# A change to a kernel

A Trainium2 kernel in raw Bass. Each change is traced through the code before it is run; then its result is given, and at the end why.

## The inputs

From the reference program:

~~~python
kernel_name = 'mk_gnn_preln_d2_gnn_r8_27dfb2'
~~~

The reference program's inputs, by name, type and shape:

~~~text
x: float32 [6250, 512]
src: int32 [100000]
dst: int32 [100000]
L0_gnn_W_src: float32 [512, 512]
L0_gnn_b_src: float32 [512]
L0_gnn_W_dst: float32 [512, 512]
L0_gnn_b_dst: float32 [512]
L0_gnn_W_val: float32 [512, 512]
L0_gnn_b_val: float32 [512]
L0_gnn_attn_l: float32 [8, 64]
L0_gnn_attn_r: float32 [8, 64]
L1_gnn_W1: float32 [512, 512]
L1_gnn_b1: float32 [512]
L1_gnn_W2: float32 [512, 512]
L1_gnn_b2: float32 [512]
~~~

## The kernel

This version passes the check below. Parts that the changes do not touch are left out, as marked.

~~~python
import numpy as np
import concourse.bass as bass
from concourse import mybir
from contextlib import ExitStack
F32 = mybir.dt.float32
BF16 = mybir.dt.bfloat16
F16 = mybir.dt.float16
I32 = mybir.dt.int32
ALU = mybir.AluOpType
ACT = mybir.ActivationFunctionType
AX = mybir.AxisListType
ds = bass.ds
P = 128
N, E, D, H = 6250, 100000, 512, 8
F = D // H
KC = D // P
TILES = -(-N // P)
NP = TILES * P
LAST = N - (TILES - 1) * P
J = -(-E // P)
EP = J * P
SLOTS = 8
BANKS = 4
HALF = D // 2 + H
AW = D + H
class Cut:
    def __init__(self, chunks):
        self.chunks = chunks
        self.edges = chunks * P
        self.groups = EP // self.edges
        self.slots = SLOTS // chunks
        unroll = 2 * self.slots
# ... lines 33 to 46 stand in the diff
HB = J // JB
EB = 13
EL_BATCHES = 18
# ... lines 50 to 54 left out
NA = -(-TILES // KT)
# ... lines 56 to 60 left out
class Step:
    def __init__(self, k, j, count, inner, turn=None):
        self.k, self.j, self.count, self.inner, self.turn = k, j, count, inner, turn
    def live(self, lag=0):
        return self.inner or 0 <= self.k - lag < self.count
    def past(self, n, lag=0):
        return self.inner or self.k - lag >= n
def pipelined(eng, count, unroll, lag, body, tail=0):
    lo = -(-(lag + unroll) // unroll) * unroll
# ... lines 70 to 79 stand in the diff
    with ctx:
        def sb(name, shape, dt=F32):
            return ctx.enter_context(nc.sbuf_tensor(name, shape, dt))
        def ps(name, shape):
            return ctx.enter_context(nc.psum_tensor(name, shape, F32))
        def sem(name):
            return ctx.enter_context(nc.semaphore(name))
        def dram(name, shape, dt=F32):
            return nc.dram_tensor(name, shape, dt, kind="Internal").ap()
        src_rows = dram("src_rows", [GROUPS, GE], I32)
        dst_rows = dram("dst_rows", [GROUPS, GE], I32)
# ... lines 91 to 96 stand in the diff
        h2_tab = dram("h2_tab", [NP, D])
        h3_tab = dram("h3_tab", [NP, D])
        big = sb("big", [P, TILES * AW])
        edge = sb("edge", [P, 2 * J * H])
        rows_w = sb("rows_w", [P, SLOTS, AW])
        wmat = sb("wmat", [P, KC, D + 2 * H])
# ... lines 103 to 112 left out
        gidx = [sb(f"gidx{c.chunks}", [P, c.blocks], I32) for c in (GAT, GCN)]
# ... lines 114 to 120 left out
        nmr = sb("nmr", [P, 2])
# ... lines 122 to 129 stand in the diff
        dinv = sb("dinv", [P, TILES])
# ... lines 131 to 133 left out
        el_idx = sb("el_idx", [P, 2, EB], I32)
        el_rows = sb("el_rows", [P, 2, EB * H])
# ... lines 136 to 141 stand in the diff
        tail_st = sb("tail_st", [P, 2, H])
        carry = sb("carry", [P, H])
        el = edge[:, 0:J * H].rearrange("p (j h) -> p j h", h=H)
# ... lines 145 to 150 stand in the diff
        dist = eler_hots[:, 4 * P:6 * P].rearrange("p (c n) -> p c n", c=2)
        stat = big[:, TILES * D:TILES * (D + 6)].rearrange("p (t s) -> p t s", s=6)
        ln = small[:, 0:4, :]
        iota_i = small[:, 4:7, :].rearrange("p s t -> p (s t)")[:, 0:P].bitcast(I32)
        W_src_sb = wmat[:, :, 0:D]
        rows = rows_w[:, :, 0:D]
# ... lines 157 to 162 stand in the diff
            def __call__(self, n):
                self.at += n
                assert self.at <= self.ap.shape[1]
                return self.ap[:, self.at - n:self.at]
# ... lines 167 to 174 stand in the diff
        step_of = flat_rows[:, 0:GCN.blocks * P].bitcast(I32)
# ... lines 176 to 180 left out
        part = Region(edge[:, J * H:2 * J * H])
# ... lines 182 to 189 left out
        part = Region(rows_w[:, 2:6, :].rearrange("p s n -> p (s n)"))
        b_f = part(2 * 2 * GE).rearrange("p (b s e) -> p b s e", b=2, s=2)
        part = Region(rows_w[:, 6:8, :].rearrange("p s n -> p (s n)"))
        hot_blk = part(JB * TILES).bitcast(BF16).rearrange("p (b j n) -> p b j n", b=2, j=JB)
        part = Region(rows_w[:, 2:6, :].rearrange("p s n -> p (s n)"))
# ... lines 195 to 197 left out
        part = Region(big[:, :])
# ... lines 199 to 204 left out
        halves = [slice(half * (J // 2), (half + 1) * (J // 2)) for half in range(2)]
        b_i = [part(c.blocks * 2 * c.edges).bitcast(I32).rearrange("p (b s e) -> p b s e", b=c.blocks, s=2)
               for c in (GAT, GCN)]
# ... lines 208 to 215 left out
        tr = [ps("tr0", [P, D]), ps("tr1", [P, D])]
        sm = [ps("sm0", [P, D]), ps("sm1", [P, D])]
        hist_ps = ps("hist_ps", [P, D])
# ... lines 219 to 224 stand in the diff
        borders_in, bval_in = sem("borders_in"), sem("bval_in")
        dve_setup, folded = sem("dve_setup"), sem("folded")
        x_in = [sem(f"x_in{c}") for c in range(TILES // XL + 1)]
        stat_set, ln_set, std_set, h_set, h_turned, hT_set, eler_set = map(sem, (
# ... lines 229 to 233 left out
        srcdst_in = [sem("srcdst_in0"), sem("srcdst_in1")]
        er_scattered, er_in, w_kept, el_idx_set, sc_idx_set = map(sem, (
            "er_scattered", "er_in", "w_kept", "el_idx_set", "sc_idx_set"))
        el_placed = sem("el_placed")
        w_in = [sem(f"w_in{k}") for k in range(GAT.blocks)]
        dve_prep, pe_prep, hot_set, hot_used, std_deg, er_idx_set, w_exp = map(sem, (
            "dve_prep", "pe_prep", "hot_set", "hot_used", "std_deg", "er_idx_set", "w_exp"))
        w_turned, w_placed, e_set, big_zeroed = map(sem, ("w_turned", "w_placed", "e_set", "big_zeroed"))
# ... lines 242 to 254 stand in the diff
        xr_in = [sem("xr_in0"), sem("xr_in1")]
        x1_kept = [sem("x1_kept0"), sem("x1_kept1")]
        mids = []
        for n in ("gcn1", "gcn2"):
            mids.append(dict(
                w_in=sem(f"{n}_w_in"), y_set=sem(f"{n}_y_set"), h_set=sem(f"{n}_h_set"), turned=sem(f"{n}_turned"),
                hT_set=sem(f"{n}_hT_set"), summed=sem(f"{n}_summed"), tab_set=sem(f"{n}_tab_set"),
                seeded=sem(f"{n}_seeded"), kept=[sem(f"{n}_kept0"), sem(f"{n}_kept1")]))
        b_in = [sem("b1_in"), sem("b2_in")]
        y_set, out_set = sem("y_set"), sem("out_set")
        x1_in = x_in + [sem(f"x1_in{n}") for n in range(len(x_in), OS)]
        x1_before = [16] * len(x_in) + [0] * (OS - len(x_in))
        x1_early_in, out_kept = sem("x1_early_in"), sem("out_kept")
        def slot_total(t, par, per=16):
            return (t - par) * (per // 2) + per
        def all_kept(eng, pair, per=16):
            eng.wait_ge(pair[0], per * ((TILES + 1) // 2))
            eng.wait_ge(pair[1], per * (TILES // 2))
        waits_passed = {eng: sem(f"waits_passed_{eng}") for eng in ("pool", "dve")}
        def wait_alone(name, eng, which, value):
            eng.wait_ge(which, value)
            eng.sem_inc(waits_passed[name], 1)
# ... lines 277 to 279 left out
        prep, pe_steps = [0], [0]
        marks = {}
        @block.vector
        def _(dve):
            def did(ins):
                prep[0] += 1
                ins.then_inc(dve_prep, 1)
                dve.wait_ge(dve_prep, prep[0])
            def issue(ins):
                prep[0] += 1
                ins.then_inc(dve_prep, 1)
# ... lines 291 to 299 left out
            for n, c in enumerate((GAT, GCN)):
# ... lines 301 to 303 left out
                counted, summed = first_i.bitcast(F32), last_i.bitcast(F32)
# ... lines 305 to 308 left out
                did(dve.tensor_copy(row[:, 1, 0:G], first_i))
                did(dve.tensor_copy(row[:, 0, 0:G], last_i))
# ... lines 311 to 316 stand in the diff
                marks[f"groups{n}"] = prep[0]
# ... lines 318 to 332 left out
            for n, c in enumerate((GAT, GCN)):
# ... lines 334 to 341 left out
                cols = stepcols[n][:, :, :]
# ... lines 343 to 348 stand in the diff
                marks[f"slots{n}"] = prep[0]
                turned()
                did(dve.memset(slot_i[n][0:1, 0:LAG], 0))
                for lo in range(0, c.blocks * P, D):
                    hi = min(lo + D, c.blocks * P)
# ... lines 354 to 441 left out
            def pick(s):
# ... lines 443 to 462 left out
                if s.live(3):
                    g, par = s.k - 3, (s.j - 3) % 2
                    dve.wait_ge(el_masked, g + 1)
                    dve.tensor_reduce(edge[:, ds(g * (Q * H) + J0 * H, Q * H)].rearrange("p (q h) -> p q h", h=H),
                                      picked[:, par, :, :, :].rearrange("p q a h -> p q h a"), AX.X, ALU.add).then_inc(el_picked, 1)
            pipelined(dve, PCOLS // Q, 4, 3, pick)
            dve.wait_ge(el_picked, PCOLS // Q)
            blocks = [(n, c, b) for n, c in enumerate((GAT, GCN)) for b in range(c.blocks)]
# ... lines 471 to 482 stand in the diff
                    to_turn(i + 1)
                n_w = min(P, c.steps - b * P)
# ... lines 485 to 491 stand in the diff
            dve.wait_ge(borders_in, 32)
# ... lines 493 to 557 left out
            for b in range(GAT.blocks):
                n_w = min(P, SP - b * P)
                for q in range(4):
                    i = 4 * b + q
                    dve.wait_ge(w_turned, i + 1)
# ... lines 563 to 602 stand in the diff
                    dve.wait_ge(m["turned"], t + 1)
                    if s.past(2, lag):
                        dve.wait_ge(m["summed"], t - 1)
                    dve.tensor_copy(rows[:, 4 + par, :], tr[par][:, :]).then_inc(m["hT_set"], 1)
# ... lines 607 to 613 left out
            def residual(s):
# ... lines 615 to 629 left out
                if s.live(3):
# ... lines 631 to 636 left out
                    dve.tensor_tensor(rstd[:, par:par + 1], small[:, 7, par:par + 1], dinv[:, ds(t, 1)],
                                      ALU.mult).then_inc(x1_rstd, 1)
                    dve.wait_ge(x1_rstd, 2 * t + 2)
                    dve.tensor_scalar(nmr[:, par:par + 1], mv[:, par, 0:1], rstd[:, par:par + 1], -1.0,
                                      ALU.mult, ALU.mult).then_inc(x1_nmr, 1)
# ... lines 642 to 648 stand in the diff
                if s.live():
                    t = s.k
                    dve.scalar_tensor_tensor(acc(t), acc(t), dinv[:, ds(t, 1)], bias[:, :],
                                             ALU.mult, ALU.add).then_inc(mids[1]["y_set"], 1)
# ... lines 653 to 659 stand in the diff
                if s.live():
                    t = s.k + base
                    dve.scalar_tensor_tensor(acc(t), acc(t), dinv[:, ds(t, 1)], bias[:, :],
                                             ALU.mult, ALU.add).then_inc(y_set, 1)
                if s.live(1):
                    t = s.k - 1 + base
                    dve.wait_ge(y_set, t + 1)
# ... lines 667 to 676 stand in the diff
            sp.dma_start(src_rows.rearrange("g e -> (g e)")[0:E].rearrange("(a n) -> a n", a=16),
                         src.rearrange("(a n) -> a n", a=16)).then_inc(edges_kept, 16)
# ... lines 679 to 705 left out
            for c in range(TILES // XL):
# ... lines 707 to 723 stand in the diff
            sp.wait_ge(dve_prep, marks["er_zero"])
            sp.dma_start(er_tab[0:EP, :].rearrange("(p j) h -> p (j h)", j=J),
                         er.rearrange("p j h -> p (j h)")).then_inc(er_zeroed, 16)
# ... lines 727 to 732 stand in the diff
                sp.dma_start(low_all[:, s.j, :], low_tab[ds(s.k * Q, Q), :].rearrange("q n -> (q n)").rearrange(
                    "(a n) -> a n", a=1).broadcast_to([P, Q * P])).then_inc(low_in[s.j], 16)
            pipelined(sp, PCOLS // Q, 4, 0, load_low)
# ... lines 736 to 747 stand in the diff
                    sp.wait_ge(m["tab_set"], t + 1)
                    sp.dma_start(tab[ds(t * P, P), :], rows[:, 6 + par, :]).then_inc(m["kept"][par], 16)
# ... lines 750 to 765 left out
            sp.dma_start(bias[:, :], on_all(b1)).then_inc(b_in[0], 16)
# ... lines 767 to 785 stand in the diff
                t = s.k
                sp.wait_ge(out_set, t + 1)
                sp.dma_start(out[ds(t * P, P), :], acc(t)).then_inc(out_kept, 16)
# ... lines 789 to 801 left out
        def _(pool):
# ... lines 803 to 821 left out
            pool.iota(step_of, pattern=[[1, GCN.blocks * P]], base=0, channel_multiplier=0).then_inc(step_of_set, 1)
            pool.wait_ge(h_set, TILES)
            for n, c in enumerate((GAT, GCN)):
# ... lines 825 to 830 stand in the diff
            pool.wait_ge(el_kept, 16)
            pool.wait_ge(edges_in, 16)
# ... lines 833 to 870 left out
            for b in range(GAT.blocks):
                if b >= 2:
# ... lines 873 to 897 stand in the diff
                    wait_alone("pool", pool, m["tab_set"], t + 1)
                    pool.tensor_tensor(acc(t), rows[:, 6 + par, :], rows[:, 6 + par, :], ALU.add).then_inc(m["seeded"], 1)
            def residual(s):
# ... lines 901 to 908 left out
                seed(mids[0], s, 5)
# ... lines 910 to 921 stand in the diff
# ... lines 922 to 948 left out
            def make_onehots(a):
                per = 2 // a["cut"].chunks
                def pair(s):
# ... lines 952 to 954 left out
                    for c in range(2):
                        act.activation(dist[:, c, :], iota[:, :], ACT.Abs,
                                       bias=a["ndrel"][:, ds(n * 2 + c, 1)]).then_inc(a["dist_set"], 1)
# ... lines 958 to 963 stand in the diff
                        half = s.j // WB
                        batch = s.turn * 2 + (half + 1)
# ... lines 966 to 1010 left out
        def _(pe):
# ... lines 1012 to 1075 left out
            def pick(s):
# ... lines 1077 to 1080 left out
                for q in range(Q):
                    for kt in range(KT):
                        for part in range(3):
                            last = pe.matmul(sum_ps[bank][:, q * NA * H:(q + 1) * NA * H],
                                             src_hot[:, par, kt, q * P:(q + 1) * P], el_parts[:, part, kt::KT, :],
                                             start=(kt == 0 and part == 0), stop=(kt == KT - 1 and part == 2))
                last.then_inc(el_summed, 1)
            pipelined(pe, PCOLS // Q, 4, 0, pick)
            i = 0
# ... lines 1090 to 1096 stand in the diff
                    last.then_inc(pe_prep, 1)
                    i += 1
            for n in range(3):
                pe.wait_ge(dve_prep, marks["ends"][n])
                for i in range(2):
                    last = pe.transpose(misc[0:H, i * P:(i + 1) * P], tail_st[:, i, :], ident[:, :])
# ... lines 1103 to 1106 left out
            for b in range(GAT.blocks):
                pe.wait_ge(w_in[b], 16)
                halves = w_rows[:, b % 2, :].rearrange("p (c e h) -> p c h e", c=2, h=H)
                for q in range(4):
# ... lines 1111 to 1113 left out
                    for n in range(4):
# ... lines 1115 to 1144 stand in the diff
                    if s.live(lag):
                        t, par = s.k - lag, (s.j - lag) % 2
                        pe.wait_ge(m["h_set"], t + 1)
                        if s.past(2, lag):
                            pe.wait_ge(m["hT_set"], t - 1)
                        turn(tr[par], 2 + par, m["turned"])
                    if s.live(lag + 1):
                        t, par = s.k - lag - 1, (s.j - lag - 1) % 2
                        pe.wait_ge(m["hT_set"], t + 1)
                        if s.past(2, lag + 1):
                            pe.wait_ge(m["tab_set"], t - 1)
# ... lines 1156 to 1164 stand in the diff
    import concourse.bacc as bacc
# ... lines 1166 to 1175 left out
~~~

## The check

Each version is built for the chip and then run in the instruction-level simulator with its race detector on. The run must end, and the outputs must be finite and agree with the reference within bounds. A version can fail by a data race, a semaphore race, a deadlock, NaN or inf, wrong values, a read of memory that it has not written, or a refusal by the build. The simulator fills memory that was never written with NaN and refuses most reads of bytes that still belong to an earlier tile. The race detector takes semaphore waits and drains, with what follows from them, as order. Queue order serves between TensorE's matmuls and transposes, except in the row-tile case below; on another engine it does not order a compute instruction's write after an earlier compute instruction's read, whatever the distance. It also counts as data races, when nothing orders them, two engines on one PSUM bank and 32-partition quadrant, reads included; two matmuls from different row tiles of one tiling mode into one bank and quadrant; and two Pool instructions in which different Q7 cores both read or both write the same 16 partitions, the cores being counted from each operand's start partition. A wait on an engine's compute instruction covers its earlier compute instructions. Most reads of SBUF or PSUM bytes last written under another tensor's name are refused, padding included.

## Change 1, to the kernel above

~~~diff
--- before.py
+++ after.py
@@ -33,14 +33,20 @@
         self.steps = -(-(self.groups + TILES - 1) // unroll) * unroll
         self.blocks = -(-self.steps // P)
 GAT, GCN = Cut(2), Cut(1)
+UNITS = J // 2
+RING = {2: 4, 1: 8}
 GE = GAT.edges
 GROUPS = GAT.groups
 SP = GAT.steps
 XL = 8
 OS = 8
-EARLY_X1 = 2 * J * H // D // XL * XL
-IDX = 16
+EARLY_X1 = 20
+IDX = 24
+PER_IDX = IDX // 2
+GPAD = -(-J // IDX) * IDX
 LAG = 2
+OFFS = 8
+MSGS = 3
 PAIRS = 3
 WB = 12
 JB = 17
@@ -70,10 +76,11 @@
     hi = lo + (count - tail - lo) // unroll * unroll
     for k in range(lo):
         body(Step(k, k % unroll, count, False, k // unroll))
-    with eng.Fori(0, (hi - lo) // unroll) as i:
-        for j in range(unroll):
-            body(Step(i * unroll + (lo + j), j, count, True, i + lo // unroll))
-    for k in range(hi, count + lag):
+    if hi > lo:
+        with eng.Fori(0, (hi - lo) // unroll) as i:
+            for j in range(unroll):
+                body(Step(i * unroll + (lo + j), j, count, True, i + lo // unroll))
+    for k in range(max(lo, hi), count + lag):
         body(Step(k, k % unroll, count, False, k // unroll))
 def build(nc, x, src, dst, W_src, b_src, W_dst, b_dst, W_val, b_val, attn_l, attn_r, W1, b1, W2, b2, out):
     ctx = ExitStack()
@@ -91,6 +98,9 @@
         el_tab = dram("el_tab", [NP, H])
         er_tab = dram("er_tab", [EP + NP, H])
         w_tab = dram("w_tab", [GROUPS, GE * H])
+        ends_tab = [dram(f"ends_tab{c.chunks}", [1, UNITS], I32) for c in (GAT, GCN)]
+        need_tab = [dram(f"need_tab{c.chunks}", [c.blocks, P], I32) for c in (GAT, GCN)]
+        slot_tab = [dram(f"slot_tab{c.chunks}", [c.blocks, P], I32) for c in (GAT, GCN)]
         low_tab = dram("low_tab", [PB * P, P], F16)
         v_tab = dram("v_tab", [NP, D])
         x1_tab = dram("x1_tab", [NP, D])
@@ -122,8 +132,11 @@
         epsc = sb("epsc", [P, 1])
         twoc = sb("twoc", [P, 1])
         eler_hots = sb("eler_hots", [P, TILES * 2 * H])
-        src_flat = sb("src_flat", [P, J], I32)
-        src_step = [sb(f"src_step{c.chunks}", [P, c.steps * c.chunks], I32) for c in (GAT, GCN)]
+        src_flat = sb("src_flat", [P, GCN.steps], I32)
+        need_i = [sb(f"need_i{c.chunks}", [P, c.blocks], I32) for c in (GAT, GCN)]
+        slotcol_i = [sb(f"slotcol_i{c.chunks}", [P, c.blocks], I32) for c in (GAT, GCN)]
+        ends_row = sb("ends_row", [1, UNITS + 1], I32)
+        src_group = sb("src_group", [P, GPAD], I32)
         ndrel = [sb(f"ndrel{c.chunks}", [P, c.steps * c.chunks]) for c in (GAT, GCN)]
         slot_i = [sb(f"slot_i{c.chunks}", [1, 8 + c.blocks * P], I32) for c in (GAT, GCN)]
         hist = sb("hist", [P, TILES])
@@ -136,6 +149,9 @@
         sc_rows = sb("sc_rows", [P, SB, H])
         sc_idx = sb("sc_idx", [P, SB], I32)
         row_idx = sb("row_idx", [P, 2, IDX], I32)
+        slot_row = [src_flat[0:1, 0:GAT.steps], src_flat[0:1, 0:GCN.steps]]
+        need_row = [src_flat[0:1, GAT.steps:GAT.steps + GAT.steps // 2],
+                    ndrel[0][0:1, 0:GCN.steps // 2].bitcast(I32)]
         edgecols_i = sb("edgecols_i", [P, 2], I32)
         edgecols = sb("edgecols", [P, 2])
         stepcols = [sb(f"stepcols{c.chunks}", [P, 6, c.blocks]) for c in (GAT, GCN)]
@@ -145,6 +161,9 @@
         top = edge[:, J * H:2 * J * H].rearrange("p (j h) -> p j h", h=H)
         w_step = edge[:, 0:SP * 2 * H].rearrange("p (w q) -> p w q", q=2 * H)
         w_rows = edge[:, SP * 2 * H:SP * 2 * H + 2 * GE * H].rearrange("p (b n) -> p b n", b=2)
+        msgs = edge[:, SP * 2 * H:SP * 2 * H + MSGS * 2 * AW].rearrange("p (m c n) -> p m c n", m=MSGS, n=AW)
+        gcn_ring = edge[:, 0:2 * RING[1] * D].rearrange("p (s n) -> p s n", n=D)
+        early_x1 = edge[:, 2 * RING[1] * D:2 * RING[1] * D + 8 * D].rearrange("p (s n) -> p s n", n=D)
         rden = edge[:, SP * 2 * H + 2 * GE * H:SP * 2 * H + 2 * GE * H + TILES * H].rearrange("p (t h) -> p t h", h=H)
         eler = eler_hots[:, :].rearrange("p (t q) -> p t q", q=2 * H)
         onehot = eler_hots[:, 0:4 * P].rearrange("p (b c n) -> p b c n", b=2, c=2)
@@ -157,6 +176,8 @@
         W_dst_sb = rows[:, 0:KC, :]
         attn_sb = rows[:, KC:KC + 2, :]
         bsd_sb = rows[:, KC + 2:KC + 4, :]
+        def x1_early(t):
+            return early_x1[:, t, :] if t < 8 else rows[:, t - 8, :] if t < 16 else wmat[:, t - 16, 0:D]
         class Region:
             def __init__(self, ap):
                 self.ap, self.at = ap, 0
@@ -167,8 +188,8 @@
         part = Region(edge[:, :])
         fold = part(KC * D).rearrange("p (k n) -> p k n", k=KC)
         bfold = part(2 * D).rearrange("p (s n) -> p s n", s=2)
-        g_i = [[src_step[1][0:1, 0:GAT.groups], src_step[1][0:1, GAT.groups:2 * GAT.groups]],
-               [src_step[0][0:1, 0:GCN.groups], ndrel[0][0:1, 0:GCN.groups].bitcast(I32)]]
+        g_i = [[src_group[0:1, 0:GAT.groups], src_group[0:1, GAT.groups:2 * GAT.groups]],
+               [ndrel[1][0:1, 0:GCN.groups].bitcast(I32), ndrel[0][0:1, 0:GCN.groups].bitcast(I32)]]
         g_row = [part(2 * c.blocks * P)[0:1, :].rearrange("p (s g) -> p s g", s=2) for c in (GAT, GCN)]
         assert part.at <= J * H
         flat_rows = rows_w[:, :, :].rearrange("p s n -> p (s n)")
@@ -219,6 +240,7 @@
         misc = ps("misc", [P, D])
         sum_ps, half_ps = mm + tr, sm + [hist_ps, misc]
         w_ps = [bank[:, 0:WB * 2 * H].rearrange("p (w q) -> p w q", q=2 * H) for bank in (sum_ps[3], half_ps[3])]
+        ends_kept, tabs_kept, tabs_in, chunks_in = map(sem, ("ends_kept", "tabs_kept", "tabs_in", "chunks_in"))
         pad_set, const_set, ident_set, edges_kept, fold_in, edges_in, dst_in = map(sem, (
             "pad_set", "const_set", "ident_set", "edges_kept", "fold_in", "edges_in", "dst_in"))
         firsts_in = [sem("firsts_in0"), sem("firsts_in1")]
@@ -242,13 +264,21 @@
         low_kept, src_hot_set, el_summed, a_hot_set, el_masked, el_picked = map(sem, (
             "low_kept", "src_hot_set", "el_summed", "a_hot_set", "el_masked", "el_picked"))
         low_in = [sem(f"low_in{b}") for b in range(4)]
+        gcn_rows_in = [sem(f"gcn_rows_in{u}") for u in range(RING[1])]
+        gat_rows_in = [sem(f"gat_rows_in{u}") for u in range(RING[2])]
+        w_col_set = sem("w_col_set")
+        idx_in = [sem("idx_in0"), sem("idx_in1")]
+        batches = [len(range(b * PER_IDX, UNITS, 2 * PER_IDX)) for b in range(2)]
         agg = []
-        for n, c in (("gat", 0), ("gcn1", 1), ("gcn2", 1)):
+        for n, (name, c) in enumerate((("gat", 0), ("gcn1", 1), ("gcn2", 1))):
+            units = RING[(GAT, GCN)[c].chunks]
             agg.append(dict(
-                cut=(GAT, GCN)[c], src=src_step[c], ndrel=ndrel[c], slot=slot_i[c],
-                rows_in=[sem(f"{n}_rows_in{u}") for u in range((GAT, GCN)[c].slots)],
-                idx_set=sem(f"{n}_idx_set"), dist_set=sem(f"{n}_dist_set"), onehot_set=sem(f"{n}_onehot_set"),
-                msg_set=sem(f"{n}_msg_set"), step_sum=sem(f"{n}_step_sum"), acc_added=sem(f"{n}_acc_added")))
+                cut=(GAT, GCN)[c], ndrel=ndrel[c], slot=slot_i[c], units=units, freed=1 + c,
+                rows_in=(gat_rows_in, gcn_rows_in)[c], idx_before=[16 * n * batches[b] for b in range(2)],
+                rows_before=[32 * (n == 2) * len(range(u, UNITS, units)) for u in range(units)],
+                rows_ready=sem(f"{name}_rows_ready"), slot_free=sem(f"{name}_slot_free"),
+                dist_set=sem(f"{name}_dist_set"), onehot_set=sem(f"{name}_onehot_set"),
+                msg_set=sem(f"{name}_msg_set"), step_sum=sem(f"{name}_step_sum"), acc_added=sem(f"{name}_acc_added")))
         xb_set, w_ps_set = sem("xb_set"), sem("w_ps_set")
         rden_set, xr_scaled, x1_set, x1_stat, x1_var, x1_std, x1_rstd, x1_nmr = map(sem, (
             "rden_set", "xr_scaled", "x1_set", "x1_stat", "x1_var", "x1_std", "x1_rstd", "x1_nmr"))
@@ -311,6 +341,8 @@
                 did(dve.scalar_tensor_tensor(counted, row[:, 0, 0:G], 1.0, row[:, 1, 0:G], ALU.add, ALU.subtract))
                 did(dve.tensor_tensor_scan(summed, ones[0:1, 0:1].to_broadcast([1, G]), counted, 0.0, ALU.mult, ALU.add))
                 did(dve.tensor_tensor(row[:, 0, 0:G], summed, counted, ALU.subtract))
+                did(dve.tensor_copy(first_i, summed))
+                marks[f"ends{n}"] = prep[0]
                 did(dve.tensor_tensor(summed, row[:, 1, 0:G], row[:, 0, 0:G], ALU.subtract))
                 did(dve.tensor_copy(row[:, 1, 0:1], summed[:, 0:1]))
                 did(dve.tensor_tensor(row[:, 1, 1:G], summed[:, 1:G], summed[:, 0:G - 1], ALU.subtract))
@@ -343,6 +375,14 @@
                 did(dve.tensor_copy(cols[:, 0:2, :], sm[1][:, 0:2 * c.blocks].rearrange("p (b v) -> p v b", v=2)))
                 did(dve.tensor_scalar(gidx[n][:, :], cols[:, 0, :], -1.0, None, ALU.add))
                 marks[f"gidx{n}"] = prep[0]
+                if n == 0:
+                    did(dve.tensor_copy(need_i[n][:, :], cols[:, 0, :]))
+                else:
+                    did(dve.tensor_scalar(need_i[n][:, :], gidx[n][:, :], 1, None, ALU.arith_shift_right))
+                    did(dve.tensor_scalar(need_i[n][:, :], need_i[n][:, :], 1.0, None, ALU.add))
+                did(dve.tensor_scalar(slotcol_i[n][:, :], gidx[n][:, :], (RING[2], 2 * RING[1])[n] - 1, None, ALU.bitwise_and))
+                did(dve.tensor_scalar(slotcol_i[n][:, :], slotcol_i[n][:, :], float((2 * AW, D)[n]), None, ALU.mult))
+                marks[f"slotcol{n}"] = prep[0]
                 did(dve.tensor_tensor(cols[:, 4, :], cols[:, 1, :], stepf[:, 0:c.blocks], ALU.add))
                 did(dve.tensor_scalar(tile0[n][:, :], cols[:, 4, :], float(P), None, ALU.mult))
                 did(dve.tensor_scalar(cols[:, 5, :], cols[:, 4, :], float(TILES - 1), float(AW), ALU.min, ALU.mult))
@@ -471,12 +511,17 @@
             def to_turn(i):
                 n, c, b = blocks[i]
                 if b == 0:
-                    dve.wait_ge(srcdst_in[n], 16 * 2 * c.blocks)
+                    if n == 1:
+                        dve.wait_ge(chunks_in, 32)
+                    dve.wait_ge(srcdst_in[n], 16 * c.blocks)
                 half = b_f[:, i % 2, :, 0:c.edges]
-                issue(dve.tensor_copy(half[:, 0, :], b_i[n][:, b, 0, :]))
+                if n == 1:
+                    issue(dve.tensor_copy(half[:, 0, :], b_i[n][:, b, 0, :]))
                 issue(dve.tensor_scalar(half[:, 1, :], b_i[n][:, b, 1, :], tile0[n][:, b:b + 1], -1.0,
                                         ALU.subtract, ALU.mult))
                 marks[f"block{i}"] = prep[0]
+            dve.wait_ge(ends_kept, 32)
+            issue(dve.memset(src_group[:, GCN.groups:GPAD], 0))
             to_turn(0)
             for i, (n, c, b) in enumerate(blocks):
                 if i + 1 < len(blocks):
@@ -485,7 +530,9 @@
                 turned()
                 got = tr[i % 2][:, 0:2 * c.edges].rearrange("p (s c w) -> p s w c", s=2, c=c.chunks)
                 at = slice(b * P * c.chunks, (b * P + n_w) * c.chunks)
-                issue(dve.tensor_copy(src_step[n][:, at].rearrange("p (w c) -> p w c", c=c.chunks), got[:, 0, 0:n_w, :]))
+                if n == 1:
+                    n_g = min(P, c.groups - b * P)
+                    issue(dve.tensor_copy(src_group[:, b * P:b * P + n_g], tr[i % 2][:, 0:n_g]))
                 issue(dve.tensor_copy(ndrel[n][:, at].rearrange("p (w c) -> p w c", c=c.chunks), got[:, 1, 0:n_w, :]))
             settle()
             marks["tables"] = prep[0]
@@ -563,40 +610,58 @@
                     dve.tensor_copy(w_step[:, b * P:b * P + n_w, 4 * q:4 * q + 4],
                                     tr[i % 2][:, :].rearrange("p (q w) -> p w q", q=4)[:, 0:n_w, :]).then_inc(w_placed, 1)
             dve.wait_ge(w_placed, 4 * GAT.blocks)
-            def aggregate(a, weighted):
-                per = 2 if weighted else 1
-                c, offs = a["cut"], [None]
-                banks = PAIRS if weighted else BANKS
+            def load_offs(a, k):
+                return nc.values_load_multi_w_load_instructions(
+                    a["slot"][0:1, ds(k, OFFS)], engines=(mybir.EngineType.DVE,), min_val=0,
+                    max_val=(TILES - 1) * AW, skip_runtime_bounds_check_because="clamped when the table is made")[1]
+            def aggregate_weighted(a):
+                offs, need, slot = [None], [None], [None]
                 def step(s):
-                    if weighted and s.live():
-                        w, u = s.k, s.j % c.slots
-                        dve.wait_ge(a["rows_in"][u], (w - u) * 8 + 32)
-                        view = rows[:, 2 * u:2 * u + 2, :].rearrange("p c (h f) -> p c h f", f=F)
+                    if s.j % OFFS == 0:
+                        if s.live():
+                            _, need[0] = nc.values_load_multi_w_load_instructions(
+                                need_row[0][:, ds(s.turn * WB + s.j // 2, OFFS // 2)],
+                                engines=(mybir.EngineType.DVE,), min_val=1, max_val=UNITS)
+                            _, slot[0] = nc.values_load_multi_w_load_instructions(
+                                slot_row[0][:, ds(s.k, OFFS)], engines=(mybir.EngineType.DVE,), min_val=0,
+                                max_val=(RING[2] - 1) * 2 * AW, skip_runtime_bounds_check_because="masked when the table is made")
+                        offs[0] = load_offs(a, s.k)
+                    if s.live():
                         weights = w_ps[s.j // WB][:, s.j % WB, :].rearrange("p (c h) -> p c h", c=2)
                         if s.j % WB == 0:
                             dve.wait_ge(w_ps_set, s.turn * 2 + (s.j // WB + 1))
-                        dve.tensor_tensor(view, view, weights.unsqueeze(3).to_broadcast([P, 2, H, F]),
-                                          ALU.mult).then_inc(a["msg_set"], 1)
-                        dve.tensor_copy(rows_w[:, 2 * u:2 * u + 2, D:AW], weights).then_inc(a["msg_set"], 1)
-                    if s.j % BANKS == 0:
-                        _, offs[0] = nc.values_load_multi_w_load_instructions(
-                            a["slot"][0:1, ds(s.k, BANKS)], engines=(mybir.EngineType.DVE,), min_val=0,
-                            max_val=(TILES - 1) * AW, skip_runtime_bounds_check_because="clamped when the table is made")
+                        if s.j % 2 == 0:
+                            dve.wait_ge(a["rows_ready"], need[0][s.j % OFFS // 2])
+                        got = flat_rows[:, ds(slot[0][s.j % OFFS], 2 * AW)].rearrange("p (c n) -> p c n", c=2)
+                        dve.tensor_tensor(msgs[:, s.j % MSGS, :, 0:D].rearrange("p c (h f) -> p c h f", f=F),
+                                          got[:, :, 0:D].rearrange("p c (h f) -> p c h f", f=F),
+                                          weights.unsqueeze(3).to_broadcast([P, 2, H, F]), ALU.mult).then_inc(a["msg_set"], 1)
                     if s.live(LAG):
-                        w, bank = s.k - LAG, (s.j - LAG) % banks
+                        w, bank = s.k - LAG, (s.j - LAG) % PAIRS
                         dve.wait_ge(a["step_sum"], w + 1)
                         if s.past(1, LAG):
-                            dve.wait_ge(a["acc_added"], per * w)
-                        o = offs[0][s.j % BANKS]
-                        if weighted:
-                            for half, bank_ps in enumerate((sum_ps[bank], half_ps[bank])):
-                                part = big[:, ds(o + half * (AW // 2), AW // 2)]
-                                dve.tensor_tensor(part, part, bank_ps[:, 0:AW // 2], ALU.add).then_inc(a["acc_added"], 1)
-                        else:
-                            dve.tensor_tensor(big[:, ds(o, D)], big[:, ds(o, D)], sum_ps[bank][:, :], ALU.add).then_inc(a["acc_added"], 1)
-                pipelined(dve, c.steps, 2 * WB if weighted else 2 * BANKS, LAG, step)
+                            dve.wait_ge(a["acc_added"], 2 * w)
+                        o = offs[0][s.j % OFFS]
+                        for half, bank_ps in enumerate((sum_ps[bank], half_ps[bank])):
+                            part = big[:, ds(o + half * (AW // 2), AW // 2)]
+                            dve.tensor_tensor(part, part, bank_ps[:, 0:AW // 2], ALU.add).then_inc(a["acc_added"], 1)
+                pipelined(dve, SP, 2 * WB, LAG, step)
+            def aggregate(a):
+                offs = [None]
+                def step(s):
+                    if s.j % OFFS == 0:
+                        offs[0] = load_offs(a, s.k)
+                    if s.live(LAG):
+                        w, bank = s.k - LAG, (s.j - LAG) % BANKS
+                        dve.wait_ge(a["step_sum"], w + 1)
+                        if s.past(1, LAG):
+                            dve.wait_ge(a["acc_added"], w)
+                        o = offs[0][s.j % OFFS]
+                        dve.tensor_tensor(big[:, ds(o, D)], big[:, ds(o, D)], sum_ps[bank][:, :], ALU.add).then_inc(a["acc_added"], 1)
+                pipelined(dve, a["cut"].steps, OFFS, LAG, step)
+            dve.wait_ge(tabs_in, 48)
             dve.wait_ge(big_zeroed, 1)
-            aggregate(agg[0], True)
+            aggregate_weighted(agg[0])
             def bank_out(m, s, lag):
                 if s.live(lag):
                     t, par = s.k - lag, (s.j - lag) % 2
@@ -642,7 +707,7 @@
                 bank_out(mids[0], s, 4)
             pipelined(dve, TILES, 2, 4, residual)
             dve.wait_ge(mids[0]["seeded"], TILES)
-            aggregate(agg[1], False)
+            aggregate(agg[1])
             dve.wait_ge(b_in[0], 16)
             dve.wait_ge(agg[1]["acc_added"], GCN.steps)
             def between(s):
@@ -653,7 +718,7 @@
                 bank_out(mids[1], s, 2)
             pipelined(dve, TILES, 2, 2, between)
             dve.wait_ge(mids[1]["seeded"], TILES)
-            aggregate(agg[2], False)
+            aggregate(agg[2])
             dve.wait_ge(b_in[1], 16)
             dve.wait_ge(agg[2]["acc_added"], GCN.steps)
             def finish(s, base, x1):
@@ -667,10 +732,10 @@
                     dve.scalar_tensor_tensor(acc(t), acc(t), 0.0, x1(s.k - 1, (s.j - 1) % OS),
                                              ALU.max, ALU.add).then_inc(out_set, 1)
             dve.wait_ge(x1_early_in, 16 * EARLY_X1)
-            pipelined(dve, EARLY_X1, OS, 1, lambda s: finish(s, 0, lambda k, slot: edge[:, ds(k * D, D)]))
+            pipelined(dve, EARLY_X1, OS, 1, lambda s: finish(s, 0, lambda k, slot: x1_early(k)))
             def loaded(k, slot):
                 dve.wait_ge(x1_in[slot], (k - slot) * (16 // OS) + (16 + x1_before[slot]))
-                return rows[:, slot, :]
+                return gcn_ring[:, slot, :]
             pipelined(dve, TILES - EARLY_X1, OS, 1, lambda s: finish(s, EARLY_X1, loaded))
         @block.sync
         def _(sp):
@@ -707,17 +772,31 @@
                 sp.dma_start(big[:, c * XL * D:(c + 1) * XL * D].rearrange("p (t d) -> p t d", d=D),
                              x[c * XL * P:(c + 1) * XL * P, :].rearrange("(t p) d -> p t d", p=P)).then_inc(x_in[c], 16)
             sp.dma_start(first(TILES - 1)[0:LAST, :], x[(TILES - 1) * P:N, :]).then_inc(x_in[TILES // XL], 16)
-            sp.dma_start(src_flat[:, :], src_rows.rearrange("g e -> (g e)").rearrange("(p j) -> p j", j=J)).then_inc(edges_in, 16)
+            sp.dma_start(src_flat[:, 0:J], src_rows.rearrange("g e -> (g e)").rearrange("(p j) -> p j", j=J)).then_inc(edges_in, 16)
             sp.wait_ge(folded, 10)
             sp.dma_start(wmat[:, :, 0:D], W_val.rearrange("(k p) n -> p k n", p=P)).then_inc(wval_in, 16)
             with nc.allow_non_contiguous_dma(reason="single dst at the borders of partitions"):
                 sp.dma_start(edgecols_i[1:P, 0:1], dst_flat[0:P - 1, J - 1:J]).then_inc(borders_in, 16)
                 sp.dma_start(edgecols_i[0:P - 1, 1:2], dst_flat[1:P, 0:1]).then_inc(borders_in, 16)
+                for n in range(2):
+                    sp.wait_ge(dve_prep, marks[f"ends{n}"])
+                    ends = g_i[n][0] if n == 0 else g_i[n][0].rearrange("a (u two) -> a u two", two=2)[:, :, 1]
+                    sp.dma_start(ends_tab[n], ends).then_inc(ends_kept, 16)
+                for n in range(2):
+                    sp.wait_ge(dve_prep, marks[f"slotcol{n}"])
+                    sp.dma_start(need_tab[n].rearrange("b p -> p b"), need_i[n][:, :]).then_inc(tabs_kept, 16)
+                    sp.dma_start(slot_tab[n].rearrange("b p -> p b"), slotcol_i[n][:, :]).then_inc(tabs_kept, 16)
             def keep_v(s):
                 t, par = s.k, s.j
                 sp.wait_ge(v_set, 2 * t + 2)
                 sp.dma_start(v_tab[ds(t * P, P), :], rows[:, par, :]).then_inc(v_kept[par], 16)
             pipelined(sp, TILES, 2, 0, keep_v)
+            sp.wait_ge(h_set, TILES)
+            src_chunks = src_rows.rearrange("g (c e) -> (g c) e", e=P)
+            whole = GCN.groups // P
+            sp.dma_start(b_i[1][:, 0:whole, 0, :], src_chunks[0:whole * P, :].rearrange(
+                "(b p) e -> p b e", p=P)).then_inc(chunks_in, 16)
+            sp.dma_start(b_i[1][0:GCN.groups - whole * P, whole, 0, :], src_chunks[whole * P:, :]).then_inc(chunks_in, 16)
             sp.wait_ge(eler_set, TILES)
             sp.dma_start(el_tab.rearrange("(t p) h -> p t h", p=P), eler[:, :, 0:H]).then_inc(el_kept, 16)
             sp.dma_start(wmat[:, :, 0:D], W1.rearrange("(k p) n -> p k n", p=P)).then_inc(mids[0]["w_in"], 16)
@@ -727,6 +806,37 @@
             sp.wait_ge(dve_prep, marks["low_T"])
             sp.dma_start(low_tab.rearrange("(b r) n -> r b n", r=P), low_T[:, :, :]).then_inc(low_kept, 16)
             sp.wait_ge(low_kept, 16)
+            def load_tabs(n):
+                steps = (GAT, GCN)[n].steps
+                sp.wait_ge(ends_kept, 32)
+                sp.wait_ge(tabs_kept, 64)
+                sp.dma_start(ends_row[:, 0:UNITS], ends_tab[n]).then_inc(tabs_in, 16)
+                sp.dma_start(slot_row[n], slot_tab[n].rearrange("b p -> (b p)")[0:steps].rearrange(
+                    "(a n) -> a n", a=1)).then_inc(tabs_in, 16)
+                with nc.allow_non_contiguous_dma(reason="the count of every second step"):
+                    sp.dma_start(need_row[n], need_tab[n].rearrange("b p -> (b p)")[0:steps].rearrange(
+                        "(a n two) -> a n two", a=1, two=2)[:, :, 1]).then_inc(tabs_in, 16)
+            def load_idx(at, b):
+                sp.dma_start(row_idx[:, b, :], src_group[:, ds(at, IDX)]).then_inc(idx_in[b], 16)
+            def relay(a, done):
+                units, freed, free = a["units"], a["freed"], [None]
+                def step(s):
+                    g, u = s.k, s.j % units
+                    sp.wait_ge(a["rows_in"][u], (g - u) * (32 // units) + (32 + a["rows_before"][u]))
+                    sp.sem_inc(a["rows_ready"], 1)
+                    if s.j % PER_IDX == 0 and (s.inner or g + PER_IDX < UNITS):
+                        load_idx((s.turn * 2 + (s.j // PER_IDX + 1)) * IDX, (s.j // PER_IDX + 1) % 2)
+                    if s.j % 4 == 0:
+                        lo = freed if not s.inner and g == 0 else 0
+                        n = 4 if s.inner else min(4, UNITS - g)
+                        _, ends = nc.values_load_multi_w_load_instructions(
+                            ends_row[:, ds(g + lo - freed, n - lo)], engines=(mybir.EngineType.SP,), min_val=1,
+                            max_val=a["cut"].steps)
+                        free[0] = (None,) * lo + tuple(ends)
+                    if s.past(freed):
+                        sp.wait_ge(done, free[0][s.j % 4])
+                        sp.sem_inc(a["slot_free"], 1)
+                pipelined(sp, UNITS, 2 * PER_IDX, 0, step)
             def load_low(s):
                 if s.past(4):
                     sp.wait_ge(src_hot_set, (s.k - 3) * KT)
@@ -736,12 +846,18 @@
             sp.wait_ge(er_scattered, 16 * TILES)
             sp.dma_start(er.rearrange("p j h -> p (j h)"),
                          er_tab[0:EP, :].rearrange("(p j) h -> p (j h)", j=J)).then_inc(er_in, 16)
+            sp.wait_ge(dve_prep, marks["tables"])
+            load_idx(0, 0)
+            sp.wait_ge(el_placed, EL_BATCHES)
+            load_tabs(0)
             by_part = w_tab.rearrange("g n -> (g n)").rearrange("(p n) -> p n", p=P)
             for half, at in enumerate(halves):
                 at = slice(at.start * H, at.stop * H)
                 sp.wait_ge(w_exp, half + 1)
                 sp.dma_start(by_part[:, at], edge[:, at]).then_inc(w_kept, 16)
+            relay(agg[0], agg[0]["msg_set"])
             sp.wait_ge(rden_set, 2)
+            load_tabs(1)
             def keep_table(m, tab, s, lag):
                 if s.live(lag):
                     t, par = s.k - lag, (s.j - lag) % 2
@@ -767,19 +883,24 @@
             sp.wait_ge(mids[0]["summed"], TILES)
             sp.dma_start(wmat[:, :, 0:D], W2.rearrange("(k p) n -> p k n", p=P)).then_inc(mids[1]["w_in"], 16)
             all_kept(sp, x1_kept)
-            def fetch_early(s):
-                sp.wait_ge(agg[1]["acc_added"], s.k * 32 + 32)
-                sp.dma_start(edge[:, ds(s.k * D, D)], x1_tab[ds(s.k * P, P), :]).then_inc(x1_early_in, 16)
-            assert 32 * EARLY_X1 <= GCN.steps
-            pipelined(sp, EARLY_X1, 2, 0, fetch_early)
+            sp.wait_ge(tabs_in, 96)
+            load_idx(0, 0)
+            relay(agg[1], agg[1]["step_sum"])
+            for t in range(8):
+                sp.dma_start(x1_early(t), x1_tab[t * P:(t + 1) * P, :]).then_inc(x1_early_in, 16)
             def between(s):
                 keep_table(mids[1], h3_tab, s, 0)
             pipelined(sp, TILES, 2, 0, between)
             sp.wait_ge(mids[1]["y_set"], TILES)
             sp.dma_start(bias[:, :], on_all(b2)).then_inc(b_in[1], 16)
+            load_idx(0, 0)
+            all_kept(sp, mids[1]["kept"])
+            for t in range(8, EARLY_X1):
+                sp.dma_start(x1_early(t), x1_tab[t * P:(t + 1) * P, :]).then_inc(x1_early_in, 16)
+            relay(agg[2], agg[2]["step_sum"])
             sp.wait_ge(agg[2]["acc_added"], GCN.steps)
             def load_x1(k, slot):
-                sp.dma_start(rows[:, slot, :], x1_tab[ds((k + EARLY_X1) * P, P), :]).then_inc(x1_in[slot], 16)
+                sp.dma_start(gcn_ring[:, slot, :], x1_tab[ds((k + EARLY_X1) * P, P), :]).then_inc(x1_in[slot], 16)
             for slot in range(OS):
                 load_x1(slot, slot)
             def keep_early(s):
@@ -825,6 +946,8 @@
                 pool.wait_ge(dve_prep, marks[f"gidx{n}"])
                 for b in range(c.blocks):
                     for s, tab in enumerate((src_rows, dst_rows)):
+                        if s == 0:
+                            continue
                         by_group = tab if c.chunks == 2 else tab.rearrange("g (c e) -> (g c) e", e=c.edges)
                         pool.indirect_dma_start(b_i[n][:, b, s, :], None, by_group,
                                                 bass.IndirectOffsetOnAxis(ap=gidx[n][:, b:b + 1], axis=0)).then_inc(srcdst_in[n], 16)
@@ -873,25 +996,22 @@
                     pool.wait_ge(w_turned, 4 * (b - 1))
                 pool.indirect_dma_start(w_rows[:, b % 2, :], None, w_tab,
                                         bass.IndirectOffsetOnAxis(ap=gidx[0][:, b:b + 1], axis=0)).then_inc(w_in[b], 16)
-            def gather(tab, a):
-                c = a["cut"]
-                per = IDX // c.chunks
+            def gather(tab, a, ring):
                 def step(s):
-                    w, u, b = s.k, s.j % c.slots, s.j // per
-                    if s.past(c.slots):
-                        wait_alone("pool", pool, a["step_sum"], w - c.slots + 1)
-                    if s.j % per == 0:
-                        pool.tensor_copy(row_idx[:, b, :], a["src"][:, ds(w * c.chunks, IDX)]).then_inc(a["idx_set"], 1)
-                        wait_alone("pool", pool, a["idx_set"], s.turn * 2 + (b + 1))
-                    for i in range(c.chunks):
-                        slot, n = u * c.chunks + i, (s.j % per) * c.chunks + i
+                    g, u, b = s.k, s.j % a["units"], s.j // PER_IDX
+                    if s.past(a["units"]):
+                        wait_alone("pool", pool, a["slot_free"], g - a["units"] + 1)
+                    if s.j % PER_IDX == 0:
+                        wait_alone("pool", pool, idx_in[b], s.turn * 16 + (16 + a["idx_before"][b]))
+                    for i in range(2):
+                        n = s.j % PER_IDX * 2 + i
                         pool.indirect_dma_start(
-                            rows[:, slot, :], None, tab,
+                            ring[:, 2 * u + i, :], None, tab,
                             bass.IndirectOffsetOnAxis(ap=row_idx[:, b, n:n + 1], axis=0)).then_inc(a["rows_in"][u], 16)
-                pipelined(pool, c.steps, 2 * per, 0, step)
+                pipelined(pool, UNITS, 2 * PER_IDX, 0, step)
             pool.wait_ge(dve_prep, marks["tables"])
             all_kept(pool, v_kept)
-            gather(v_tab, agg[0])
+            gather(v_tab, agg[0], rows)
             def seed(m, s, lag):
                 if s.live(lag):
                     t, par = s.k - lag, (s.j - lag) % 2
@@ -910,12 +1030,14 @@
             pipelined(pool, TILES, 2, 5, residual)
             all_kept(pool, mids[0]["kept"])
             all_kept(pool, x1_kept)
-            gather(h2_tab, agg[1])
+            pool.wait_ge(mids[0]["seeded"], TILES)
+            gather(h2_tab, agg[1], gcn_ring)
             def between(s):
                 seed(mids[1], s, 3)
             pipelined(pool, TILES, 2, 3, between)
             all_kept(pool, mids[1]["kept"])
-            gather(h3_tab, agg[2])
+            pool.wait_ge(mids[1]["seeded"], TILES)
+            gather(h3_tab, agg[2], gcn_ring)
         @block.scalar
         def _(act):
             act.wait_ge(const_set, 9)
@@ -958,6 +1080,9 @@
                     act.wait_ge(a["dist_set"], 2 * n + 2)
                     if s.past(2):
                         act.wait_ge(a["step_sum"], per * (n - 1))
+                    if per == 1:
+                        act.activation(msgs[:, s.j % MSGS, :, D:AW], w_step[:, ds(n, 1), :].rearrange("p w (c h) -> p (w c) h", c=2),
+                                       ACT.Copy).then_inc(w_col_set, 1)
                     act.activation(onehot[:, s.j % 2, :, :], dist[:, :, :], ACT.Relu,
                                    bias=ones[:, 0:1], scale=-1.0).then_inc(a["onehot_set"], 1)
                     if per == 1 and s.j % WB == 2:
@@ -1090,7 +1215,7 @@
             for c in (GAT, GCN):
                 for b in range(c.blocks):
                     pe.wait_ge(dve_prep, marks[f"block{i}"])
-                    for s in range(2):
+                    for s in range(1 if c.chunks == 2 else 0, 2):
                         for h in range(c.chunks):
                             last = pe.transpose(tr[i % 2][:, (c.chunks * s + h) * P:(c.chunks * s + h + 1) * P],
                                                 b_f[:, i % 2, s, h * P:(h + 1) * P], ident[:, :])
@@ -1115,30 +1240,41 @@
                         c, h = divmod(4 * q + n, H)
                         last = pe.transpose(tr[i % 2][:, n * P:(n + 1) * P], halves[:, c, h, :], ident[:, :])
                     last.then_inc(w_turned, 1)
-            def aggregate(a, weighted):
-                c = a["cut"]
-                per, banks = (2, PAIRS) if weighted else (1, BANKS)
+            def aggregate_weighted(a):
                 def step(s):
-                    w, u, bank = s.k, s.j % c.slots, s.j % banks
-                    if weighted:
-                        pe.wait_ge(a["onehot_set"], w + 1)
-                        pe.wait_ge(a["msg_set"], 2 * w + 2)
-                        hots = [onehot[:, s.j % 2, n, :] for n in range(2)]
-                    else:
-                        pe.wait_ge(a["onehot_set"], s.turn * (c.slots // 2) + (s.j // 2 + 1))
-                        pe.wait_ge(a["rows_in"][u], (w - u) * 2 + 16)
-                        hots = [onehot[:, s.j // 2 % 2, s.j % 2, :]]
-                    if s.past(banks):
-                        pe.wait_ge(a["acc_added"], per * (w - banks + 1))
-                    halves = ((sum_ps[bank], 0, AW // 2), (half_ps[bank], AW // 2, AW)) if weighted else ((sum_ps[bank], 0, D),)
-                    for n, hot in enumerate(hots):
-                        for bank_ps, lo, hi in halves:
-                            last = pe.matmul(bank_ps[:, 0:hi - lo], hot, rows_w[:, c.chunks * u + n, lo:hi],
-                                             start=(n == 0), stop=(n == c.chunks - 1))
+                    w, bank = s.k, s.j % PAIRS
+                    pe.wait_ge(a["onehot_set"], w + 1)
+                    pe.wait_ge(w_col_set, w + 1)
+                    pe.wait_ge(a["msg_set"], w + 1)
+                    if s.past(PAIRS):
+                        pe.wait_ge(a["acc_added"], 2 * (w - PAIRS + 1))
+                    for n in range(2):
+                        for bank_ps, lo, hi in ((sum_ps[bank], 0, AW // 2), (half_ps[bank], AW // 2, AW)):
+                            last = pe.matmul(bank_ps[:, 0:hi - lo], onehot[:, s.j % 2, n, :], msgs[:, s.j % MSGS, n, lo:hi],
+                                             start=(n == 0), stop=(n == 1))
                     last.then_inc(a["step_sum"], 1)
-                pipelined(pe, c.steps, 4 * PAIRS if weighted else 8, 0, step)
+                pipelined(pe, SP, 4 * PAIRS, 0, step)
+            def aggregate(a):
+                need, slot = [None], [None]
+                def step(s):
+                    w, bank = s.k, s.j % BANKS
+                    if s.j == 0:
+                        _, need[0] = nc.values_load_multi_w_load_instructions(
+                            need_row[1][:, ds(s.turn * (OFFS // 2), OFFS // 2)], engines=(mybir.EngineType.PE,),
+                            min_val=1, max_val=UNITS)
+                        _, slot[0] = nc.values_load_multi_w_load_instructions(
+                            slot_row[1][:, ds(w, OFFS)], engines=(mybir.EngineType.PE,), min_val=0,
+                            max_val=(2 * RING[1] - 1) * D, skip_runtime_bounds_check_because="masked when the table is made")
+                    if s.j % 2 == 0:
+                        pe.wait_ge(a["onehot_set"], s.turn * (OFFS // 2) + (s.j // 2 + 1))
+                        pe.wait_ge(a["rows_ready"], need[0][s.j // 2])
+                    if s.past(BANKS):
+                        pe.wait_ge(a["acc_added"], w - BANKS + 1)
+                    pe.matmul(sum_ps[bank][:, :], onehot[:, s.j // 2 % 2, s.j % 2, :], edge[:, ds(slot[0][s.j], D)],
+                              start=True, stop=True).then_inc(a["step_sum"], 1)
+                pipelined(pe, a["cut"].steps, OFFS, 0, step)
             pe.wait_ge(w_placed, 4 * GAT.blocks)
-            aggregate(agg[0], True)
+            aggregate_weighted(agg[0])
             def dense_layer(m, lag):
                 pe.wait_ge(m["w_in"], 16)
                 def step(s):
@@ -1156,9 +1292,10 @@
                         product(mm[par][:, :], 4 + par, lambda k: wmat[:, k, 0:D], m["summed"])
                 pipelined(pe, TILES, 2, lag + 1, step)
             dense_layer(mids[0], 0)
-            aggregate(agg[1], False)
+            pe.wait_ge(tabs_in, 96)
+            aggregate(agg[1])
             dense_layer(mids[1], 0)
-            aggregate(agg[2], False)
+            aggregate(agg[2])
 _INS = ["x", "src", "dst", "L0_gnn_W_src", "L0_gnn_b_src", "L0_gnn_W_dst", "L0_gnn_b_dst", "L0_gnn_W_val", "L0_gnn_b_val",
         "L0_gnn_attn_l", "L0_gnn_attn_r", "L1_gnn_W1", "L1_gnn_b1", "L1_gnn_W2", "L1_gnn_b2"]
 def kernel(**inputs):
~~~

### Trace

1. The diff, hunk by hunk.
 - Constants: UNITS=391, RING {2:4, 1:8}, EARLY_X1=20, IDX=24, PER_IDX=12, GPAD=792, OFFS, MSGS.
 - `pipelined`: skips an empty Fori.
 - DRAM: `ends_tab`, `need_tab`, `slot_tab`.
 - SBUF: `src_step` goes; `src_group`, `ends_row`, `need_i`, `slotcol_i` come. `slot_row` and `need_row` alias `src_flat` and `ndrel[0]`.
 - Views of `edge`: `msgs`, `gcn_ring`, `early_x1`. `x1_early(t)` spreads over `edge`, `rows` and `wmat`. `g_i` moves.
 - Semaphores: shared `gcn_rows_in`, `idx_in`, `rows_ready`, `slot_free`, `w_col_set` and others.
 - DVE: ends and slot tables, source turning for GCN only, `aggregate_weighted`, `aggregate`, `finish` sources.
 - SP: table and chunk DMAs, `load_tabs`, `load_idx`, `relay`, early x1 loads.
 - Pool: no source gathers, unit gather, `seeded` waits. ACT: weight columns into `msgs`. PE: register-addressed rows.

2. Sizes. J=782 and TILES=49, so `edge` has 12512 floats. `gcn_ring` is 0..8192 and `early_x1` 8192..12288. `w_step` is 0..7040, `msgs` 7040..10160, `rden` 11136..11528. All fit. SBUF loses 880+832 words of `src_step` and gains about 50+22+392+792+16 words, so it shrinks. `src_flat` holds 832, enough for `slot_row[1]` and for 440+220 in the GAT case.

3. Group tables. `first_i` is scratch for `counted`; `tensor_copy(first_i, summed)` comes after the last printed use of `counted`, and `summed` lives in `last_i`. The memset of `src_group` and the later writes could overtake the ends DMA; `dve.wait_ge(ends_kept, 32)` closes that. For GCN the ends are the odd chunks, 782/2=391 values.

4. Chunk source load. `whole`=6, and the last block loads only 14 partitions of `b_i[1][:, 6, 0, :]`, while the copy reads all 128. Is this unwritten memory? The bytes lie in `big`, mostly covered by x loads under the same name; the exact offset is left out. The extra columns are not kept, because `n_g` is 14. No failure is shown here.

5. Relay arithmetic, GAT. The unroll is 24: lo=24, hi=384, tail 384..390. At g=0, `free` is (None, ends 0, 1, 2); at g=4, ends 3..6 are loaded and j=4 uses ends[3]. At g=388, three values, ends 387..389. The row wait for g=5 is (5-1)*8+32=64 on unit sem 1, its second pair. Pool at g=4 waits slot_free 1, which relay step 1 gives after `msg_set` reaches ends[0]. Correct.

6. Could the pair wait deadlock? DVE step 2k in unit g may need unit g+1 ready. SP publishes g+1 once past step g, which needs only ends[g-1], at most 2k, already met. For GCN `freed` is 2, so the relay needs ends[g-2], and Pool runs up to eight units ahead. No cycle.

7. Index buffers. Relay step 12 reloads buffer 0 with batch 2 while Pool may use batch 1. Batch 0's gathers (units 0..11) have all been waited for through `rows_in`. The last batch is 32, columns 768..792, exactly GPAD. Batches per buffer are 17 and 16, which matches `idx_before`. The initial `load_idx(0, 0)` of the later aggregations follows a whole relay. Closed, also as a semaphore race.

8. `msgs` reuse. DVE step w writes slot w%3. Its step w-1 waited `step_sum` for w-2, so step w-3 is finished. ACT waits `step_sum` w-1, stronger. The columns 0:D and D:AW are disjoint, and PE waits on both `msg_set` and `w_col_set`. How ACT first waits for `w_placed` is in omitted lines.

9. GCN ring. The first GCN gather writes `edge` 0..8192 without a slot wait. `pool.wait_ge(mids[0]["seeded"], TILES)` and the chain through the residual put it after the `w_step` and `msgs` readers. For agg2, rows_before is 32 times the units per slot (49 for slot 0), so shared counts agree. The early loads t=0..7 into `early_x1` follow relay(agg1), whose `step_sum` waits depend on DVE work after the residual, so `rden` is finished.

10. Early loads t=8..19. SP runs `pipelined(sp, TILES, 2, 0, between)`, waits `mids[1]["y_set"]`, loads the bias and indices, runs `all_kept(sp, mids[1]["kept"])`, then issues `sp.dma_start(x1_early(t), ...)`. For t=14 and t=15 the destination is `rows[:, 6, :]` and `rows[:, 7, :]`. Who still reads these? `keep_table` reads them as DMA sources, and `kept` covers that. Pool's seed also reads them: `pool.tensor_tensor(acc(t), rows[:, 6 + par, :], rows[:, 6 + par, :], ALU.add).then_inc(m["seeded"], 1)`.

11. Does anything put that read first? For t=48, par=0: `tab_set` reaching 49 releases both SP's table DMA and Pool's seed, independently. SP then waits for 16*25 and 16*24 on `kept`, increments that come only from its own DMAs. `y_set` comes from the DVE before the dense layer of that tile. A hidden producer-side wait on `seeded` could cover only seeds earlier than the tile it writes, because seed 48 itself follows `tab_set` 49. So seed 48's read of rows[6] is unordered with the t=14 DMA. Tile 47 and rows[7] look the same unless some wait for tile 48 covers them; tile 48 is enough.

12. Could a wait elsewhere help? Pool's new `wait_ge(mids[1]["seeded"], TILES)` guards Pool's gathers, and the DVE's guards its aggregation. SP takes part in neither before these loads; relay(agg2) comes after them. The DMAs could land late enough for values to survive, but the Trainium skill says engines run in parallel and synchronize only through semaphores, so time is not order.

13. The other early destinations. rows[4:6] were read by PE as `hT`; `tab_set` 49 follows `summed` 49, which covers these. `wmat` was read by the same products. `gcn_ring` x1 loads wait `agg[2]["acc_added"]`. These close.

14. Weighing. The counts, ring protocol and space hold where they are printed. The one fault found is SP overwriting rows[6] (possibly rows[7]) while Pool's last seed may still read it. No schedule supplies the missing order, so the race detector should report a write after an unordered read. The forecast is a data race.

Verdict before the run: it fails with a data race (chance of passing: 7 in 100).

### Result

The version failed with a data race.

~~~text
RaceCondition: Single-core race (core 0)
WRITE(rows_w) without proper synchronization with prior op READ(rows_w) which is Pool instruction #2083, but this WRITE is only synchronized with Pool instructions through #2081. The current op is SDMA packets on HWDGE queue of SP (qSPDynamicHW) engines 0,1,2,3,4,5,6,7,8,9,10,11,12,13,14,15 (#514 on engine 0).
Prior Instruction I-9513 :  PL TensorTensor out=[dt.float32@big_set+24960:[[25480, 128], [1, 512]]] in=[dt.float32@rows_w_set+3120:[[4160, 128], [1, 512]], dt.float32@rows_w_set+3120:[[4160, 128], [1, 512]]] op=AluOpType.add  update:S[gcn2_seeded]++1
Current Instruction I-6859 :  SP DMACopy out=[dt.float32@rows_w_set+3120:[[4160, 128], [1, 512]]] in=[dt.float32@x1_tab_set+917504:[[512, 128], [1, 512]]] queue=qSPDynamicHW mode=Copy oob_is_err=True cce_op=AluOpType.bypass single_packet=False ant_dge_precooked=True  update:S[x1_early_in]+=16
~~~

## Trying a fix

Steps 10 and 11 found this fault. Source offset 917504 is tile 14, `rows_w_set+3120` is `rows[6]`, and the Pool read at `big_set+24960` is seed 48, #2083, beyond #2081. SP needs `mids[1]["seeded"]` at TILES before the loads from t=8, which also covers `rows[7]`.

~~~diff
--- before.py
+++ after.py
@@ -896,4 +896,5 @@
             load_idx(0, 0)
             all_kept(sp, mids[1]["kept"])
+            sp.wait_ge(mids[1]["seeded"], TILES)
             for t in range(8, EARLY_X1):
                 sp.dma_start(x1_early(t), x1_tab[t * P:(t + 1) * P, :]).then_inc(x1_early_in, 16)
~~~

Pool increments `gcn2_seeded` once per tile, so 49 puts every seed read of `rows[6]` and `rows[7]` before the SP loads. The seeds depend on table work already started and on nothing SP issues later, so no cycle appears. The remaining risk is in code that the run had not reached: the second GCN relay with its shared counts, and the left-out output loop, now with EARLY_X1 at 20 instead of 24. The printed counts agree, so a pass is likely. Chance of passing: 85 in 100.

The patched version passed the check.

The pass confirms that this wait closes the reported race and that no second fault shows in the check; the patched version was not run on a chip. It is a cure. It holds back all twelve loads, although only t=14 and t=15 write slots 6 and 7, so it orders somewhat more than the race needs. The wait could stand just before t=14 (not run). The rest of the change stays.

## Why change 1 failed

The rule is in the code and the message: a write on another queue must be ordered, by a wait or a chain of waits, after the earlier read. Before the change, SP wrote x1 into `rows` only after `sp.wait_ge(agg[2]["acc_added"], GCN.steps)`. PE's waits on `rows_in` led back to Pool's gathers, which stood behind the seeds and behind `wait_alone` on `idx_set`.

A chip could be harmed too. The Trainium skill says engines synchronize only through semaphores and calls unsynced access to the same memory a real hazard, so a late seed 48 could write doubled x1 values into the accumulator as its starting value (not run).

The trace in hindsight. Steps 10 and 11 decided it and hold. One detail of step 3 is false: the memset covers only columns 782 to 791 of `src_group`, which the ends DMA, reading columns 0 to 390, never touches; the later copies into `src_group` and `ndrel` are what the wait on `ends_kept` guards. In step 1 the word "shared" does not fit `rows_ready` and `slot_free`, which are made anew for each aggregation, nor `w_col_set`, which only the first aggregation uses. The message names only the slot 6 pair; the added wait covers tile 47 and `rows[:, 7, :]` too. Step 4 rested on an unseen offset, step 8 on omitted ACT waits, and step 11 reasoned around hidden producer waits; the patched version passed, so none of these fails the check.

To carry over. When a load is moved earlier into a buffer that an earlier phase used, list every engine that reads or writes that buffer and match its last access to a wait, direct or through a chain, that the loading queue passes before the load. A wait on that queue's own DMAs says nothing of another engine released by the same semaphore.
